# A change to a kernel

A Trainium2 kernel in raw Bass. Each change is traced through the code before it is run; then its result is given, and at the end why.

## The inputs

The reference program's inputs, by name, type and shape:

~~~text
x: float32 [1250, 128]
src: int32 [20000]
dst: int32 [20000]
edge_attr_50: float32 [20000, 50]
edge_weight: float32 [20000]
L0_gnn_f_w0: float32 [50, 128]
L0_gnn_f_b0: float32 [128]
L0_gnn_f_w1: float32 [128, 128]
L0_gnn_f_b1: float32 [128]
L0_gnn_f_w2: float32 [128, 128]
L0_gnn_f_b2: float32 [128]
L0_gnn_f_w3: float32 [128, 128]
L0_gnn_f_b3: float32 [128]
L0_gnn_lin1_w: float32 [128, 128]
L0_gnn_lin2_w: float32 [128, 128]
L0_gnn_lin2_b: float32 [128]
L0_gnn_lin_w: float32 [128, 128]
L0_gnn_lin_b: float32 [128]
~~~

## The kernel

This version passes the check below. Parts that the changes do not touch are left out, as marked.

~~~python
from contextlib import ExitStack
import concourse.bass as bass
from concourse import mybir
NODES, EDGES, FEAT, EDGE_FEAT = 1250, 20000, 128, 50
CUTOFF = 10.0
PI = 3.141592653589793
LN_EPS = 1e-5
TILE = 125
TILES = EDGES // TILE
TILES_PER_GROUP = 4
GROUP = TILE * TILES_PER_GROUP
GROUPS = EDGES // GROUP
PAIRS = GROUPS // 2
PAIR_TILES = 2 * TILES_PER_GROUP
ROWS = 128
NODE_CHUNKS = -(-NODES // ROWS)
NODES_PAD = NODE_CHUNKS * ROWS
FULL_CHUNKS = NODES // ROWS
REST = NODES - FULL_CHUNKS * ROWS
WINDOW = 64
MAX_PASSES = -(-NODES // WINDOW)
LAST_WINDOW = 2 * WINDOW
AGG_COLS = NODES + LAST_WINDOW
ODD_BASE = 64
RAW_GROUPS = 2
LN_STEPS = 8
GATHER_SLOTS = 8
TURN_PAIRS = 4
TURNS = PAIRS // TURN_PAIRS
LAST_TURN = TURNS - 1
LOAD_TURNS = PAIRS // 2
PICK_TILE = TILES_PER_GROUP - 1
FIRST_PICK = 3
PICKS = PAIRS - 1 - FIRST_PICK
def gathers_of(g):
    return TILES_PER_GROUP - (g % 2 and FIRST_PICK <= g // 2 < PAIRS - 1)
def uses_through(k):
    return k // TURN_PAIRS + (k % TURN_PAIRS > 0)
def gnn_layer(nc, lin1_xT, x_nodes, srcT, edge_tables, picked_src, dst_groups, edge_attrT, w_mlp, w_node, biases, row_b3, out):
    fp32 = mybir.dt.float32
    int32 = mybir.dt.int32
    bf16 = mybir.dt.bfloat16
    fp16 = mybir.dt.float16
    ALU = mybir.AluOpType
    ACT = mybir.ActivationFunctionType
    AX_X = mybir.AxisListType.X
    GELU = ACT.Gelu_apprx_tanh
    with ExitStack() as ctx:
        def sb(name, shape, dt=fp32):
            return ctx.enter_context(nc.sbuf_tensor(name, shape, dt))
        def sem(name):
            return ctx.enter_context(nc.semaphore(name))
        lin1_xT_sb = sb("lin1_xT_sb", [FEAT, FEAT + NODES_PAD])
        w_mlp_sb = sb("w_mlp_sb", [FEAT, 4, FEAT])
        w_node_sb = sb("w_node_sb", [FEAT, 2, FEAT])
        biases_sb = sb("biases_sb", [FEAT, 5])
        row_b3_sb = sb("row_b3_sb", [TILE, FEAT])
        xT_biased = sb("xT_biased", [FEAT, NODES_PAD])
        x_redo = sb("x_redo", [FEAT, LAST_WINDOW])
        xf_sb = sb("xf_sb", [ROWS, NODE_CHUNKS, FEAT])
        xf_dram = nc.dram_tensor("xf_dram", [NODES, FEAT], fp32, kind="Internal").ap()
        tables = sb("tables", [ROWS, 2, TILES], int32)
        dst_f = sb("dst_f", [TILE, TILES])
        dst_rel = sb("dst_rel", [TILE, TILES])
        clamped = sb("clamped", [TILE, TILES])
        cosine = sb("cosine", [TILE, TILES])
        inside = sb("inside", [TILE, TILES])
        not_above = sb("not_above", [TILE, TILES])
        half_cos = sb("half_cos", [TILE, TILES])
        cut = sb("cut", [TILE, TILES])
        half_pi = sb("half_pi", [TILE, 1])
        act_scratch = sb("act_scratch", [TILE, 2])
        dstg_i = sb("dstg_i", [GROUPS, GROUP], int32)
        dstg_f = sb("dstg_f", [GROUPS, GROUP])
        lo_hi = sb("lo_hi", [GROUPS, 2])
        ident = sb("ident", [ROWS, ROWS])
        ones = sb("ones", [GROUPS, ROWS])
        diag = sb("diag", [GROUPS, 2, GROUPS])
        iota_i = sb("iota_i", [ROWS, MAX_PASSES * WINDOW], int32)
        iota_f = sb("iota_f", [ROWS, MAX_PASSES * WINDOW])
        lo_row = sb("lo_row", [1, GROUPS])
        last_lo = sb("last_lo", [ROWS, 1])
        last_hi = sb("last_hi", [1, 1])
        last_span = sb("last_span", [1, 1])
        spans = sb("spans", [1, GROUPS])
        max_span = sb("max_span", [1, 1])
        pass_needed = sb("pass_needed", [1, MAX_PASSES])
# ... lines 88 to 104 left out
        messages = sb("messages", [TILE, 4, TILES_PER_GROUP, FEAT])
        hit = sb("hit", [TILE, PAIR_TILES, WINDOW])
        onehot = sb("onehot", [TILE, 2, PAIR_TILES, WINDOW])
        hit_last = sb("hit_last", [TILE, PAIR_TILES, LAST_WINDOW])
        onehot_last = sb("onehot_last", [TILE, PAIR_TILES, LAST_WINDOW])
        aggT = sb("aggT", [FEAT, AGG_COLS])
        picked_i = sb("picked_i", [1, PICKS * TILE], int32)
# ... lines 112 to 117 left out
        nodeT = sb("nodeT", [FEAT, NODES_PAD])
        redoT = sb("redoT", [FEAT, LAST_WINDOW])
        stats = sb("stats", [ROWS, NODE_CHUNKS + 1, 6])
        mean_var = sb("mean_var", [ROWS, NODE_CHUNKS + 1, 2])
# ... lines 122 to 125 left out
        normed = sb("normed", [ROWS, NODE_CHUNKS, FEAT])
        normed_redo = sb("normed_redo", [LAST_WINDOW, FEAT])
        def bank(name):
            return ctx.enter_context(nc.psum_tensor(name, [128, 512], fp32))
# ... lines 130 to 139 left out
        out_bank = (ps23[1], ps_pick, ps1[0][:, 2 * FEAT:4 * FEAT])
        redo_bank = ps1[1][:, 0:LAST_WINDOW]
        out_redo = ps23[0][0:LAST_WINDOW, 0:FEAT]
        columns_bank = ps_agg[0:TILE, LAST_WINDOW:LAST_WINDOW + WINDOW]
        cut_from = LAST_WINDOW + WINDOW
        cut_bank = ps_agg[0:TILE, cut_from:cut_from + TILES]
        last_columns = ps_agg[0:TILE, cut_from + TILES:cut_from + TILES + LAST_WINDOW]
        def out_rows_of(c):
            k = c // 4
            return out_bank[k][:, (c - 4 * k) * FEAT:(c - 4 * k + 1) * FEAT]
# ... lines 150 to 170 left out
        edge_loaded = [sem(f"edge_loaded_{s}") for s in range(2)]
        loads_drained = sem("loads_drained")
        raw_landed = [sem(f"raw_landed_{g}") for g in range(RAW_GROUPS)]
        raw_turned = sem("raw_turned")
# ... lines 175 to 178 left out
        xf_stored = sem("xf_stored")
        out_stored = sem("out_stored")
        consts_ready = sem("consts_ready")
        diag_ready = sem("diag_ready")
# ... lines 183 to 201 left out
        scatter_done = sem("scatter_done")
        agg_added = sem("agg_added")
        last_landed = [sem(f"last_landed_{t}") for t in range(TILES_PER_GROUP)]
        last_message = sem("last_message")
        columns_copied = sem("columns_copied")
        copies_begun = sem("copies_begun")
        raw_used = sem("raw_used")
        gather_landed = [sem(f"gather_landed_{s}") for s in range(GATHER_SLOTS)]
        x_biased = sem("x_biased")
        pass_closed = sem("pass_closed")
        redo_normed = sem("redo_normed")
        stats_seen = sem("stats_seen")
        node2_done = sem("node2_done")
        node_gelu_done = sem("node_gelu_done")
        node3_done = sem("node3_done")
        ln_step = sem("ln_step")
        var_done = sem("var_done")
        std_done = sem("std_done")
        shift_done = sem("shift_done")
        normed_done = [sem(f"normed_done_{k}") for k in range(3)]
        message_credit = GATHER_SLOTS
        agg_credit = 2
        bias4_credit = 2
        close_credit = 3
        block = ctx.enter_context(nc.Block())
        @block.sync
        def _(sp):
            def load_edges(pair, slot):
                for b in range(2):
                    sp.dma_start(edge_in[b * ODD_BASE:b * ODD_BASE + EDGE_FEAT, slot, :],
                                 edge_attrT[bass.ds(pair, 1), b, :, :].rearrange("o f e -> (o f) e"))\
                        .then_inc(edge_loaded[slot], 16)
            sp.dma_start(src_idx[:, :], srcT).then_inc(src_loaded, 16)
            sp.dma_start(lin1_xT_sb[:, 0:x_split], lin1_xT[:, 0:x_split]).then_inc(x_first_loaded, 16)
            sp.dma_start(lin1_xT_sb[:, x_split:FEAT + NODES], lin1_xT[:, x_split:FEAT + NODES])\
                .then_inc(x_second_loaded, 16)
            sp.dma_start(tables[:, :, :], edge_tables).then_inc(tables_loaded, 16)
            load_edges(0, 0)
            load_edges(1, 1)
            xf_rows = xf_dram[0:FULL_CHUNKS * ROWS, :].rearrange("(c p) f -> p c f", p=ROWS)
            for k, (c0, c1) in enumerate(chunk_cuts):
                sp.wait_ge(xf_copied, k + 1)
                full = min(c1, FULL_CHUNKS)
                sp.dma_start(xf_rows[:, c0:full, :], xf_sb[:, c0:full, :]).then_inc(xf_stored, 16)
            sp.dma_start(xf_dram[FULL_CHUNKS * ROWS:NODES, :], xf_sb[0:REST, FULL_CHUNKS, :]).then_inc(xf_stored, 16)
            sp.wait_ge(passes_ready, 1)
            passes = sp.value_load(passes_i[0:1, 0:1], min_val=1, max_val=MAX_PASSES)
            sp.wait_ge(last_base_ready, 1)
            out_rows = out[0:FULL_CHUNKS * ROWS, :].rearrange("(c p) f -> p c f", p=ROWS)
            with sp.Fori(0, passes) as r:
                redo_row = sp.value_load(redo_col[0:1, bass.ds(r, 1)], min_val=0, max_val=NODES - LAST_WINDOW)
                with sp.Fori(0, LOAD_TURNS) as j:
                    next_even = sp.snap((j * 2 + 2) % PAIRS)
                    next_odd = sp.snap((j * 2 + 3) % PAIRS)
                    sp.wait_ge(l1_done, r * GROUPS + j * 4 + 2)
                    load_edges(next_even, 0)
                    sp.wait_ge(l1_done, r * GROUPS + j * 4 + 4)
                    load_edges(next_odd, 1)
                for k, (c0, c1) in enumerate(pieces):
                    sp.wait_ge(normed_done[k], r + 1)
                    full = min(c1, FULL_CHUNKS)
                    sp.dma_start(out_rows[:, c0:full, :], normed[:, c0:full, :]).then_inc(out_stored, 16)
                sp.dma_start(out[FULL_CHUNKS * ROWS:NODES, :], normed[0:REST, FULL_CHUNKS, :]).then_inc(out_stored, 16)
                sp.wait_ge(redo_normed, r + 1)
                sp.wait_ge(out_stored, r * 80 + 64)
                sp.sem_inc(pass_closed, 1)
                sp.dma_start(out[bass.ds(redo_row, LAST_WINDOW), :], normed_redo[:, :]).then_inc(out_stored, 16)
            for q in range(2):
                sp.wait_ge(edge_loaded[q], passes * (32 * LOAD_TURNS) + 32)
                sp.sem_inc(loads_drained, 1)
            sp.wait_ge(out_stored, passes * 80)
            sp.sem_inc(loads_drained, 1)
        @block.gpsimd
        def _(pool):
            nc.gpsimd.iota(iota_i[:, :], pattern=[[1, MAX_PASSES * WINDOW]], base=0, channel_multiplier=0)\
                .then_inc(consts_ready, 1)
            nc.gpsimd.memset(ones[:, :], 1.0).then_inc(consts_ready, 1)
            nc.gpsimd.memset(ident[:, :], 0.0).then_inc(consts_ready, 1)
            nc.gpsimd.iota(node_ids_i[:, :], pattern=[[ROWS, NODE_CHUNKS]], base=0, channel_multiplier=1)\
                .then_inc(consts_ready, 1)
            pool.wait_ge(consts_ready, 4)
            nc.gpsimd.affine_select(out=ident[:, :], in_=ident[:, :], compare_op=ALU.not_equal, fill=1.0,
                                    base=0, pattern=[[-1, ROWS]], channel_multiplier=1).then_inc(consts_ready, 1)
            pool.wait_ge(src_loaded, 16)
            for g in range(RAW_GROUPS):
                for t in range(TILES_PER_GROUP):
                    tile = g * TILES_PER_GROUP + t
                    nc.gpsimd.indirect_dma_start(
                        out=raw_x[:, g, t, :], out_offset=None, in_=x_nodes[:, :],
                        in_offset=bass.IndirectOffsetOnAxis(ap=src_idx[:, tile:tile + 1], axis=0),
                    ).then_inc(raw_landed[g], 16)
            pool.wait_ge(passes_ready, 1)
            passes = pool.value_load(passes_i[0:1, 0:1], min_val=1, max_val=MAX_PASSES)
            pool.wait_ge(xf_stored, 64)
            with pool.Fori(0, passes) as r:
                for g in range(RAW_GROUPS, GROUPS):
                    b = g % GATHER_SLOTS
                    ahead = g - (GATHER_SLOTS - 1) - (GATHER_SLOTS if g // 2 == TURN_PAIRS else 0)
                    pool.wait_ge(message_done, r * GROUPS + (message_credit + ahead))
                    pool.sem_inc(group_begun, 1)
                    for t in range(gathers_of(g)):
                        tile = g * TILES_PER_GROUP + t
                        nc.gpsimd.indirect_dma_start(
                            out=gathered[0:TILE, b, t, :], out_offset=None, in_=xf_dram[:, :],
                            in_offset=bass.IndirectOffsetOnAxis(ap=src_idx[0:TILE, tile:tile + 1], axis=0),
                        ).then_inc(gather_landed[b] if g < GROUPS - 1 else last_landed[t], 16)
        @block.scalar
        def _(act):
            act.dma_start(dstg_i[:, :], dst_groups).then_inc(groups_loaded, 16)
            act.dma_start(w_mlp_sb[:, :, :], w_mlp).then_inc(w_loaded, 16)
            act.dma_start(biases_sb[:, :], biases).then_inc(w_loaded, 16)
            act.dma_start(row_b3_sb[:, :], row_b3.to_broadcast((TILE, FEAT))).then_inc(w_loaded, 16)
            act.dma_start(picked_i[:, :], picked_src).then_inc(picked_loaded, 16)
            act.wait_ge(clamped_ready, 2)
            nc.scalar.activation(cosine[:, :], clamped[:, :], ACT.Sin, bias=half_pi[:, 0:1],
                                 scale=-PI / CUTOFF).then_inc(cosine_ready, 1)
            for k, (c0, c1) in enumerate(chunk_cuts):
                act.wait_ge(xf_product, k + 1)
                nc.scalar.activation(xf_sb[:, c0:c1, :], xf_bank[k][:, 0:(c1 - c0) * FEAT]
                                     .rearrange("p (c f) -> p c f", f=FEAT), ACT.Copy).then_inc(xf_copied, 1)
            nc.scalar.activation(act_scratch[:, 0:1], half_pi[:, 0:1], GELU)
            act.dma_start(w_node_sb[:, :, :], w_node).then_inc(late_loaded, 16)
            def gelu(out_ap, in_ap, layer, done):
                if layer is None:
                    nc.scalar.activation(out_ap, in_ap, GELU).then_inc(done, 1)
                else:
                    nc.scalar.activation(out_ap, in_ap, GELU, bias=biases_sb[:, layer:layer + 1]).then_inc(done, 1)
            act.wait_ge(w_loaded, 48)
            def gelu1(before, p, b):
                act.wait_ge(l1_done, before * (2 * TURN_PAIRS) + (2 * p + b + 1))
                gelu(h1[:, b, :], ps1[b][:, 0:GROUP], 0, act1_done)
            def gelu2(before, p, b):
                act.wait_ge(l2_done, before * (2 * TURN_PAIRS) + (2 * p + b + 1))
                gelu(h2[:, b, :], ps23[b][:, 0:GROUP], 1, act2_done)
            def gelu3(before, p, b):
                act.wait_ge(l3_done, before * (2 * TURN_PAIRS) + (2 * p + b + 1))
                gelu(h3[:, b, :], ps23[b][:, 0:GROUP], 2, act3_done)
            def gelu4(before, p, b):
                act.wait_ge(bias4_done, before * (2 * TURN_PAIRS) + (2 * p + b + bias4_credit + 1))
                slot = (2 * p + b) % 4
                gelu(h4[:, slot, :, :], pre4[:, slot, :, :], None, act4_done)
            def copy_raw(r, g):
                act.wait_ge(raw_turned, r * RAW_GROUPS + g + 1)
                nc.scalar.activation(raw_xT[:, g, :], ps_raw[g][:, :], ACT.Copy).then_inc(raw_copied, 1)
# ... lines 346 to 348 left out
            act.wait_ge(passes_ready, 1)
            passes = act.value_load(passes_i[0:1, 0:1], min_val=1, max_val=MAX_PASSES)
            with act.Fori(0, passes) as r:
                first = r * TURNS
                gelu2(first, 0, 0)
# ... lines 354 to 358 left out
                def pair(before, p):
                    gelu4(before, p - 1, 0)
                    gelu2(before, p, 0)
                    gelu2(before, p, 1)
                    gelu4(before, p - 1, 1)
                    gelu1(before, p + 1, 0)
                    gelu1(before, p + 1, 1)
                    if p == 1:
                        copy_raw(r, 0)
                        copy_raw(r, 1)
                    elif p == 3:
                        nc.scalar.activation(xT_biased[:, :], xT_sb, ACT.Identity, bias=biases_sb[:, 4:5])\
                            .then_inc(x_biased, 1)
                        act.wait_ge(last_base_ready, 1)
                        redo = act.value_load(redo_col[0:1, bass.ds(r, 1)], min_val=0, max_val=NODES - LAST_WINDOW)
                        nc.scalar.activation(x_redo[:, :], lin1_xT_sb[:, bass.ds(redo + FEAT, LAST_WINDOW)], ACT.Identity,
                                             bias=biases_sb[:, 4:5]).then_inc(x_biased, 1)
                    gelu3(before, p, 0)
                    gelu3(before, p, 1)
# ... lines 378 to 385 left out
                def node_gelu(k):
                    n0, n1 = pieces[k][0] * ROWS, pieces[k][1] * ROWS
                    act.wait_ge(node2_done, r * 4 + (k + 1))
                    gelu(nodeT[:, n0:n1], node_bank[k][:, 0:n1 - n0], 3, node_gelu_done)
                def root(k, c0, c1):
                    act.wait_ge(var_done, r * 4 + (k + 1))
                    nc.scalar.activation(std[:, c0:c1].rearrange("p (c o) -> p c o", o=1), mean_var[:, c0:c1, 1:2],
                                         ACT.Sqrt, bias=eps[:, 0:1]).then_inc(std_done, 1)
                node_gelu(0)
# ... lines 395 to 405 left out
                act.wait_ge(node2_done, r * 4 + 4)
                gelu(redoT[:, :], redo_bank, 3, node_gelu_done)
                nc.scalar.activation(act_scratch[:, 1:2], half_pi[:, 0:1], ACT.Sqrt)
                root(3, NODE_CHUNKS, NODE_CHUNKS + 1)
                act.sem_inc(pass_closed, 1)
        @block.tensor
        def _(pe):
            pe.wait_ge(pad_zeroed, 1)
            for k, (c0, c1) in enumerate(chunk_cuts):
                if k == 0:
                    pe.wait_ge(x_first_loaded, 16)
                if k == 1:
                    pe.wait_ge(x_second_loaded, 16)
                for c in range(c0, c1):
                    last = nc.tensor.matmul(xf_bank[k][:, (c - c0) * FEAT:(c - c0 + 1) * FEAT],
                                            xT_sb[:, c * ROWS:(c + 1) * ROWS], lin1_sb, start=True, stop=True)
                last.then_inc(xf_product, 1)
            pe.wait_ge(consts_ready, 5)
            pe.wait_ge(diag_ready, 2)
            nc.tensor.matmul(ps_agg[:, 0:2 * GROUPS], ones[0:GROUPS, :],
                             diag[:, :, :].rearrange("p a g -> p (a g)"), start=True, stop=True).then_inc(rows_ready, 1)
            pe.wait_ge(w_loaded, 48)
            def layer1(loads, slot):
                pe.wait_ge(edge_loaded[slot], loads)
                for b in range(2):
                    rows = slice(b * ODD_BASE, b * ODD_BASE + EDGE_FEAT)
                    nc.tensor.matmul(ps1[b][:, 0:GROUP], w0[b], edge_in[rows, slot, :],
                                     start=True, stop=True).then_inc(l1_done, 1)
            layer1(32, 0)
            pe.wait_ge(passes_ready, 1)
            passes = pe.value_load(passes_i[0:1, 0:1], min_val=1, max_val=MAX_PASSES)
            with pe.Fori(0, passes) as r:
                def layer2(before, p, b):
                    pe.wait_ge(act1_done, before * (2 * TURN_PAIRS) + (2 * p + b + 1))
                    nc.tensor.matmul(ps23[b][:, 0:GROUP], w_mlp_sb[:, 1, :], h1[:, b, :],
                                     start=True, stop=True).then_inc(l2_done, 1)
                def layer3(before, p, b):
                    pe.wait_ge(act2_done, before * (2 * TURN_PAIRS) + (2 * p + b + 1))
                    nc.tensor.matmul(ps23[b][:, 0:GROUP], w_mlp_sb[:, 2, :], h2[:, b, :],
                                     start=True, stop=True).then_inc(l3_done, 1)
                def layer4(before, p, b):
                    g = before * (2 * TURN_PAIRS) + (2 * p + b)
                    pe.wait_ge(act3_done, g + 1)
                    pe.wait_ge(bias4_done, g + (bias4_credit - 1))
                    for t in range(TILES_PER_GROUP):
                        last = nc.tensor.matmul(ps4[b][0:TILE, t * FEAT:(t + 1) * FEAT],
                                                h3[:, b, t * TILE:(t + 1) * TILE], w_mlp_sb[:, 3, :],
                                                start=True, stop=True)
                    last.then_inc(l4_done, 1)
                def next_layer1(before, p):
                    layer1(before * (16 * TURN_PAIRS) + 32 * ((p + 1) // 2 + 1), (p + 1) % 2)
                def scatter_last(t):
                    b, tile = t // TILES_PER_GROUP, t % TILES_PER_GROUP
                    if t == 0:
                        pe.wait_ge(message_done, r * GROUPS + (GROUPS - 1 + message_credit))
                    elif b == 1 and tile < TILES_PER_GROUP - 1:
                        pe.wait_ge(last_message, r * (TILES_PER_GROUP - 1) + tile + 1)
                    elif b == 1:
                        pe.wait_ge(message_done, r * GROUPS + (GROUPS + message_credit))
                    ins = nc.tensor.matmul(ps_agg[:, 0:LAST_WINDOW], messages[:, 2 + b, tile, :], onehot_last[:, t, :],
                                           start=(t == 0), stop=(t == PAIR_TILES - 1))
                    if t == PAIR_TILES - 1:
                        ins.then_inc(scatter_done, 2)
                def scatter(before, p, b):
                    g, slot = before * (2 * TURN_PAIRS) + (2 * p + b), (2 * p + b) % 4
                    pe.wait_ge(message_done, g + (message_credit + 1))
                    pe.wait_ge(agg_added, before * (2 * TURN_PAIRS) + (2 * p + agg_credit))
                    for t in range(TILES_PER_GROUP):
                        last = nc.tensor.matmul(ps_agg[:, b * WINDOW:(b + 1) * WINDOW], messages[:, slot, t, :],
                                                onehot[:, p % 2, b * TILES_PER_GROUP + t, :],
                                                start=(t == 0), stop=(t == TILES_PER_GROUP - 1))
                    last.then_inc(scatter_done, 1)
                def turn_raw(g):
                    pe.wait_ge(raw_landed[g], 16 * TILES_PER_GROUP)
                    pe.wait_ge(agg_added, r * GROUPS + agg_credit)
                    pe.wait_ge(message_done, r * GROUPS + message_credit)
                    for t in range(TILES_PER_GROUP):
                        last = nc.tensor.matmul(ps_raw[g][:, t * ROWS:(t + 1) * ROWS], raw_x[:, g, t, :], ident[:, :],
                                                start=True, stop=True)
                    last.then_inc(raw_turned, 1)
                def lin1_raw(g):
                    pe.wait_ge(raw_copied, r * RAW_GROUPS + g + 1)
                    for t in range(TILES_PER_GROUP):
                        last = nc.tensor.matmul(ps_raw[g][:, t * FEAT:(t + 1) * FEAT],
                                                raw_xT[:, g, t * ROWS:(t + 1) * ROWS], lin1_sb, start=True, stop=True)
                    last.then_inc(raw_product, 1)
                def spread_pick_row(before, turn, p):
                    pe.wait_ge(picked_cast, r + 1)
                    pe.wait_ge(message_done, before * (2 * TURN_PAIRS) + (2 * p + message_credit))
                    nc.tensor.matmul(ps_pick[:, 3 * FEAT:3 * FEAT + TILE], ones_row[:, :],
                                     picked_f[0:1, bass.ds(turn * (TURN_PAIRS * TILE) + (p - FIRST_PICK) * TILE, TILE)],
                                     start=True, stop=True).then_inc(pick_row_done, 1)
                def pick_rows(turn, p):
                    pe.wait_ge(pick_ready, r * PICKS + turn * TURN_PAIRS + (p - FIRST_PICK + 1))
                    for c in range(NODE_CHUNKS):
                        last = nc.tensor.matmul(ps_pick[0:TILE, 0:3 * FEAT], pick[:, c, :],
                                                xf_parts[:, c, :, :].rearrange("p a f -> p (a f)"),
                                                start=(c == 0), stop=(c == NODE_CHUNKS - 1))
                    last.then_inc(pick_done, 1)
                def add_residual(k):
                    c0, c1 = pieces[k]
                    for c in range(c0, c1):
                        nc.tensor.matmul(out_rows_of(c), xT_biased[:, c * ROWS:(c + 1) * ROWS], ident[:, :],
                                         start=(c == c0), stop=False)
                def pair(before, turn, p, prologue):
                    if p == 1:
                        pe.wait_ge(parts_ready, 1)
                    layer4(before, p - 1, 0)
                    layer2(before, p, 0)
                    layer4(before, p - 1, 1)
                    layer2(before, p, 1)
                    next_layer1(before, p)
                    if p == 1:
                        turn_raw(0)
                        turn_raw(1)
                    elif p == 2:
                        lin1_raw(0)
                        lin1_raw(1)
                    elif p - 2 >= FIRST_PICK or not prologue:
                        pick_rows(turn, p - 2)
                    layer3(before, p, 0)
                    if p >= 2:
                        scatter(before, p - 2, 0)
                    layer3(before, p, 1)
                    if p - 1 >= FIRST_PICK or not prologue:
                        spread_pick_row(before, turn, p - 1)
                    if p >= 2:
                        scatter(before, p - 2, 1)
                pe.wait_ge(pass_closed, r * 3 + close_credit)
                first = r * TURNS
                layer2(first, 0, 0)
                layer2(first, 0, 1)
                next_layer1(first, 0)
                layer3(first, 0, 0)
                layer3(first, 0, 1)
                for p in range(1, 2 * TURN_PAIRS):
                    pair(first, 0, p, True)
                with pe.Fori(1, LAST_TURN) as j:
                    for p in (4, 5, 6, 7):
                        pair(r * TURNS + j, j, p, False)
                last = r * TURNS + LAST_TURN
                pick_rows(LAST_TURN, 2)
                layer4(last, 3, 0)
                pe.wait_ge(late_loaded, 16)
                pe.wait_ge(x_biased, r * 2 + 2)
                pe.wait_ge(last_base_ready, 1)
                redo = pe.value_load(redo_col[0:1, bass.ds(r, 1)], min_val=0, max_val=NODES - LAST_WINDOW)
                pe.wait_ge(act3_done, r * GROUPS + GROUPS)
                add_residual(0)
                scatter(last, 2, 0)
                layer4(last, 3, 1)
                scatter(last, 2, 1)
                add_residual(1)
                pe.wait_ge(agg_added, r * GROUPS + (GROUPS - 2 + agg_credit))
                pe.wait_ge(act1_done, r * GROUPS + (GROUPS + 2))
                def lin2(k):
                    n0, n1 = pieces[k][0] * ROWS, pieces[k][1] * ROWS
                    nc.tensor.matmul(node_bank[k][:, 0:n1 - n0], w_node_sb[:, 0, :], aggT[:, n0:n1],
                                     start=True, stop=True).then_inc(node2_done, 1)
                def lin(k):
                    c0, c1 = pieces[k]
                    pe.wait_ge(node_gelu_done, r * 4 + (k + 1))
                    if k == 2:
                        add_residual(2)
                    for c in range(c0, c1):
                        last = nc.tensor.matmul(out_rows_of(c), nodeT[:, c * ROWS:(c + 1) * ROWS], w_node_sb[:, 1, :],
                                                start=False, stop=(c == c1 - 1))
                    last.then_inc(node3_done, 1)
                lin2(0)
                lin2(1)
                lin2(2)
                lin(0)
                lin(1)
                lin(2)
                for t in range(TILES_PER_GROUP):
                    scatter_last(t)
                nc.tensor.matmul(out_redo, x_redo[:, :], ident[:, :], start=True, stop=False)
                for t in range(TILES_PER_GROUP, PAIR_TILES):
                    scatter_last(t)
                pe.wait_ge(agg_added, r * GROUPS + (GROUPS + agg_credit))
                nc.tensor.matmul(redo_bank, w_node_sb[:, 0, :], aggT[:, bass.ds(redo, LAST_WINDOW)],
                                 start=True, stop=True).then_inc(node2_done, 1)
                pe.wait_ge(node_gelu_done, r * 4 + 4)
                nc.tensor.matmul(out_redo, redoT[:, :], w_node_sb[:, 1, :], start=False, stop=True).then_inc(node3_done, 1)
        @block.vector
        def _(dve):
            steps = [0]
            def chain(ins):
                steps[0] += 1
                ins.then_inc(setup_step, 1)
                dve.wait_ge(setup_step, steps[0])
            nc.vector.memset(xT_sb[:, NODES:NODES_PAD], 0.0).then_inc(pad_zeroed, 1)
            nc.vector.memset(half_pi[:, :], PI / 2).then_inc(clamped_ready, 1)
            nc.vector.memset(eps[:, :], LN_EPS).then_inc(pass_closed, close_credit)
            nc.vector.memset(h4[:, 0, 0, :], 0.0).then_inc(message_done, message_credit)
            nc.vector.memset(h4[:, 1, 0, :], 0.0).then_inc(bias4_done, bias4_credit)
            chain(nc.vector.memset(aggT[:, :], 0.0))
            dve.wait_ge(groups_loaded, 16)
            chain(nc.vector.tensor_copy(dstg_f[:, :], dstg_i[:, :]))
            nc.vector.tensor_reduce(lo_hi[:, 0:1], dstg_f[:, :], axis=AX_X, op=ALU.min)
            chain(nc.vector.tensor_reduce(lo_hi[:, 1:2], dstg_f[:, :], axis=AX_X, op=ALU.max))
            dve.wait_ge(consts_ready, 5)
            nc.vector.tensor_scalar(diag[:, 0, :], ident[0:GROUPS, 0:GROUPS], lo_hi[:, 0:1], None, ALU.mult).then_inc(diag_ready, 1)
            nc.vector.tensor_scalar(diag[:, 1, :], ident[0:GROUPS, 0:GROUPS], lo_hi[:, 1:2], None, ALU.mult).then_inc(diag_ready, 1)
            dist = tables[0:TILE, 1, :].bitcast(fp32)
            dve.wait_ge(tables_loaded, 16)
            nc.vector.tensor_scalar(clamped[:, :], dist, 0.0, CUTOFF, ALU.max, ALU.min).then_inc(clamped_ready, 1)
            nc.vector.tensor_copy(iota_f[:, :], iota_i[:, :])
            nc.vector.tensor_copy(dst_f[:, :], tables[0:TILE, 0, :])
            nc.vector.tensor_scalar(not_above[:, :], dist, CUTOFF, None, ALU.is_le)
            chain(nc.vector.tensor_scalar(inside[:, :], dist, 0.0, 0.5, ALU.is_ge, ALU.mult))
            nc.vector.tensor_copy(node_ids[:, :], node_ids_i[:, :])
            dve.wait_ge(rows_ready, 1)
            starts = iota_f[0:1, :].rearrange("p (w n) -> p w n", n=WINDOW)[:, :, 0:1]
            nc.vector.tensor_copy(lo_row[:, :], ps_agg[0:1, 0:GROUPS])
            nc.vector.tensor_reduce(last_lo[:, :], ps_agg[:, GROUPS - 2:GROUPS], axis=AX_X, op=ALU.min)
            chain(nc.vector.tensor_reduce(last_hi[:, :], ps_agg[0:1, 2 * GROUPS - 2:2 * GROUPS], axis=AX_X, op=ALU.max))
            nc.vector.tensor_tensor(spans[:, 0:GROUPS - 2], ps_agg[0:1, GROUPS:2 * GROUPS - 2], lo_row[:, 0:GROUPS - 2],
                                    ALU.subtract)
            chain(nc.vector.tensor_tensor(last_span[:, :], last_hi[:, :], last_lo[0:1, :], ALU.subtract))
            chain(nc.vector.tensor_scalar(spans[:, GROUPS - 2:GROUPS], last_span[:, :].to_broadcast((1, 2)),
                                          float(WINDOW) / LAST_WINDOW, None, ALU.mult))
            chain(nc.vector.tensor_reduce(max_span[:, :], spans[:, :], axis=AX_X, op=ALU.max))
            chain(nc.vector.tensor_scalar(pass_needed[:, :], starts.rearrange("p w o -> p (w o)"), max_span[:, 0:1],
                                          None, ALU.is_le))
            chain(nc.vector.tensor_reduce(passes_f[:, :], pass_needed[:, :], axis=AX_X, op=ALU.add))
            nc.vector.tensor_copy(passes_i[:, :], passes_f[:, :]).then_inc(passes_ready, 1)
            dve.wait_ge(xf_copied, 3)
            xf_whole = [xf_bank[k][:, 0:(c1 - c0) * FEAT].rearrange("p (c f) -> p c f", f=FEAT)
                        for k, (c0, c1) in enumerate(chunk_cuts)]
            parts = [[xf_parts[:, c0:c1, part, :] for c0, c1 in chunk_cuts] for part in range(3)]
            for k in range(3):
                last = nc.vector.tensor_copy(parts[0][k], xf_whole[k])
            chain(last)
            for k in range(3):
                last = nc.vector.tensor_tensor(xf_whole[k], xf_whole[k], parts[0][k], ALU.subtract)
            chain(last)
            for k in range(3):
                last = nc.vector.tensor_copy(parts[1][k], xf_whole[k])
            chain(last)
            for k in range(3):
                last = nc.vector.tensor_tensor(parts[2][k], xf_whole[k], parts[1][k], ALU.subtract)
            last.then_inc(parts_ready, 1)
            chain(nc.vector.tensor_tensor(
                base_raw[:, :, :], starts.to_broadcast((1, MAX_PASSES, GROUPS)),
                ps_agg[0:1, 0:GROUPS].rearrange("p (o g) -> p o g", o=1).to_broadcast((1, MAX_PASSES, GROUPS)),
                ALU.add))
            nc.vector.tensor_scalar(base_col[:, :], base_raw[:, :, :].rearrange("p w g -> p (w g)"), float(NODES),
                                    None, ALU.min)
            chain(nc.vector.tensor_scalar(last_base_raw[:, :], starts.rearrange("p w o -> p (w o)"),
                                          float(LAST_WINDOW) / WINDOW, last_lo[0:1, 0:1], ALU.mult, ALU.add))
            nc.vector.tensor_scalar(last_col[:, :], last_base_raw[:, :], float(NODES), None, ALU.min)
            nc.vector.tensor_scalar(redo_col[:, :], last_base_raw[:, :], float(NODES - LAST_WINDOW), None, ALU.min)\
                .then_inc(last_base_ready, 1)
            first_last = TILES - PAIR_TILES
# ... lines 661 to 671 left out
            dve.wait_ge(passes_ready, 1)
            passes = dve.value_load(passes_i[0:1, 0:1], min_val=1, max_val=MAX_PASSES)
            dve.wait_ge(w_loaded, 48)
            with dve.Fori(0, passes) as r:
                nodes = iota_f[0:TILE, bass.ds(r * WINDOW, WINDOW)]
                columns = columns_bank.rearrange("p (o n) -> p o n", o=1).to_broadcast((TILE, PAIR_TILES, WINDOW))
                def add_bias4(before, p, b):
                    dve.wait_ge(l4_done, before * (2 * TURN_PAIRS) + (2 * p + b + 1))
                    nc.vector.tensor_tensor(
                        pre4[:, (2 * p + b) % 4, :, :], ps4[b][0:TILE, :].rearrange("p (t f) -> p t f", f=FEAT),
                        row_b3_sb[:, :].rearrange("p (o f) -> p o f", o=1).to_broadcast((TILE, TILES_PER_GROUP, FEAT)),
                        ALU.add).then_inc(bias4_done, 1)
                def weigh_onehot(turn, p):
                    tiles = bass.ds(turn * (TURN_PAIRS * PAIR_TILES) + p * PAIR_TILES, PAIR_TILES)
                    dst = dst_rel[:, tiles].rearrange("p (t o) -> p t o", o=1).to_broadcast((TILE, PAIR_TILES, WINDOW))
                    factor = cut_bank[:, tiles].rearrange("p (t o) -> p t o", o=1).to_broadcast((TILE, PAIR_TILES, WINDOW))
                    nc.vector.tensor_tensor(hit[:, :, :], dst, columns, ALU.is_equal).then_inc(hit_done, 1)
                    dve.wait_ge(hit_done, r * (PAIRS - 1) + turn * TURN_PAIRS + (p + 1))
                    return nc.vector.tensor_tensor(onehot[:, p % 2, :, :], hit[:, :, :], factor, ALU.mult)
                def message(before, p, b, rows_of_x):
                    dve.wait_ge(act4_done, before * (2 * TURN_PAIRS) + (2 * p + b + 1))
                    slot = (2 * p + b) % 4
                    return nc.vector.tensor_tensor(messages[:, slot, :, :], h4[:, slot, :, :], rows_of_x, ALU.mult)
                def message_raw(g):
                    dve.wait_ge(raw_product, r * RAW_GROUPS + g + 1)
                    return message(first, 0, g, ps_raw[g][0:TILE, :].rearrange("p (t f) -> p t f", f=FEAT))
                def columns_to_psum():
                    dve.wait_ge(raw_used, r + 1)
                    dve.sem_inc(copies_begun, 1)
                    nc.vector.tensor_copy(columns_bank, nodes).then_inc(columns_copied, 1)
                    nc.vector.tensor_copy(cut_bank, cut[:, :]).then_inc(columns_copied, 1)
                    pass_start = iota_f[0:TILE, bass.ds(r * WINDOW, 1)]
                    nc.vector.tensor_scalar(last_columns, iota_f[0:TILE, 0:LAST_WINDOW], pass_start, pass_start,
                                            ALU.add, ALU.add).then_inc(columns_copied, 1)
                    dve.wait_ge(columns_copied, r * 3 + 3)
                last_tiles = slice(TILES - PAIR_TILES, TILES)
                last_shape = (TILE, PAIR_TILES, LAST_WINDOW)
                def hit_last_pair():
                    nc.vector.tensor_tensor(
                        hit_last[:, :, :], dst_rel[:, last_tiles].rearrange("p (t o) -> p t o", o=1).to_broadcast(last_shape),
                        last_columns.rearrange("p (o n) -> p o n", o=1).to_broadcast(last_shape), ALU.is_equal)\
                        .then_inc(hit_last_done, 1)
                def weigh_last_pair():
                    dve.wait_ge(hit_last_done, r + 1)
                    nc.vector.tensor_tensor(
                        onehot_last[:, :, :], hit_last[:, :, :],
                        cut_bank[:, last_tiles].rearrange("p (t o) -> p t o", o=1).to_broadcast(last_shape), ALU.mult)
                def landed(slot, turn, p, per_use, per_pass, extra):
                    dve.wait_ge(gather_landed[slot],
                                r * (per_use * per_pass + extra) + turn * per_use + (per_use * uses_through(p) + extra))
                def message_even(before, turn, p):
                    slot = 2 * p % GATHER_SLOTS
                    landed(slot, turn, p, 64, TURNS - (p % TURN_PAIRS == 0), 0)
                    message(before, p, 0, gathered[0:TILE, slot, :, :]).then_inc(message_done, 1)
                def sum_pick(turn, p, slot):
                    number = r * PICKS + turn * TURN_PAIRS + (p - FIRST_PICK + 1)
                    dve.wait_ge(pick_done, number)
                    nc.vector.tensor_reduce(
                        gathered[0:TILE, slot, PICK_TILE, :].rearrange("p (f o) -> p f o", o=1),
                        ps_pick[0:TILE, 0:3 * FEAT].rearrange("p (a f) -> p f a", f=FEAT),
                        axis=AX_X, op=ALU.add).then_inc(pick_summed, 1)
                    dve.wait_ge(pick_summed, number)
                def message_odd(before, turn, p, picked):
                    slot = (2 * p + 1) % GATHER_SLOTS
                    if picked:
                        sum_pick(turn, p, slot)
                    landed(slot, turn, p, 48, TURNS - (p % TURN_PAIRS in (0, TURN_PAIRS - 1)),
                           16 if 0 < p % TURN_PAIRS < FIRST_PICK else 0)
                    message(before, p, 1, gathered[0:TILE, slot, :, :]).then_inc(message_done, 1)
                def message_last(before, t):
                    if t == 0:
                        dve.wait_ge(act4_done, before * (2 * TURN_PAIRS) + 2 * TURN_PAIRS)
                    dve.wait_ge(last_landed[t], r * 16 + 16)
                    ins = nc.vector.tensor_tensor(messages[:, 3, t, :], h4[:, 3, t, :],
                                                  gathered[0:TILE, GATHER_SLOTS - 1, t, :], ALU.mult)
                    if t < TILES_PER_GROUP - 1:
                        ins.then_inc(last_message, 1)
                    else:
                        ins.then_inc(message_done, 1)
                def build_pick(turn, p):
                    dve.wait_ge(pick_row_done, r * PICKS + turn * TURN_PAIRS + (p - FIRST_PICK + 1))
                    row = ps_pick[:, 3 * FEAT:3 * FEAT + TILE].rearrange("p (o e) -> p o e", o=1)\
                        .to_broadcast((ROWS, NODE_CHUNKS, TILE))
                    ids = node_ids[:, :].rearrange("p (c o) -> p c o", o=1).to_broadcast((ROWS, NODE_CHUNKS, TILE))
                    nc.vector.tensor_tensor(pick[:, :, :], row, ids, ALU.is_equal).then_inc(pick_ready, 1)
                def add_windows(before, p):
                    cols = [dve.value_load(base_col[0:1, bass.ds(before * (2 * TURN_PAIRS) + (2 * p + b), 1)], min_val=0, max_val=NODES)
                            for b in range(2)]
                    for b in range(2):
                        dve.wait_ge(scatter_done, before * (2 * TURN_PAIRS) + (2 * p + 2))
                        dve.wait_ge(agg_added, before * (2 * TURN_PAIRS) + (agg_credit + 2 * p + b))
                        window = aggT[:, bass.ds(cols[b], WINDOW)]
                        nc.vector.tensor_tensor(window, window, ps_agg[:, b * WINDOW:(b + 1) * WINDOW], ALU.add).then_inc(agg_added, 1)
                def pair(before, turn, p, prologue):
                    add_bias4(before, p - 1, 0)
                    add_bias4(before, p - 1, 1)
                    if p == 2:
                        message_raw(0).then_inc(raw_used, 1)
                        columns_to_psum()
                        weigh_onehot(turn, 0).then_inc(message_done, 1)
                        message_raw(1).then_inc(message_done, 1)
                    else:
                        weigh_onehot(turn, p - 2)
                        if prologue and p == 4:
                            hit_last_pair()
                        elif prologue and p == 5:
                            weigh_last_pair()
                        message_even(before, turn, p - 2)
                        message_odd(before, turn, p - 2, p - 2 >= FIRST_PICK or not prologue)
                    if p - 1 >= FIRST_PICK or not prologue:
                        build_pick(turn, p - 1)
                    add_windows(before, p - 2)
# ... lines 784 to 789 left out
                for p in range(2, 2 * TURN_PAIRS):
                    pair(first, 0, p, True)
                with dve.Fori(1, LAST_TURN) as j:
                    for p in (4, 5, 6, 7):
                        pair(r * TURNS + j, j, p, False)
                last = r * TURNS + LAST_TURN
                weigh_onehot(LAST_TURN, 2)
                message_even(last, LAST_TURN, 2)
                add_bias4(last, 3, 0)
                message_odd(last, LAST_TURN, 2, True)
                add_bias4(last, 3, 1)
                add_windows(last, 2)
                col = dve.value_load(last_col[0:1, bass.ds(r, 1)], min_val=0, max_val=NODES)
                ln = [0]
                def ln_chain(ins):
                    ln[0] += 1
                    ins.then_inc(ln_step, 1)
                    dve.wait_ge(ln_step, r * LN_STEPS + ln[0])
                def variance(k, c0, c1):
                    dve.wait_ge(node3_done, r * 4 + (k + 1))
                    for c in range(c0, c1):
                        ins = nc.vector.bn_stats(stats[:, c, :], out_redo if c == NODE_CHUNKS else out_rows_of(c))
                    ln_chain(ins)
                    dve.sem_inc(stats_seen, 1)
                    for c in range(c0, c1):
                        ins = nc.vector.bn_aggr(mean_var[:, c, :], stats[:, c, :])
                    ins.then_inc(var_done, 1)
                def invert(k, c0, c1):
                    dve.wait_ge(std_done, r * 4 + (k + 1))
                    ln_chain(nc.vector.reciprocal(rstd[:, c0:c1], std[:, c0:c1]))
                def negate_mean(c0, c1):
                    nc.vector.scalar_tensor_tensor(
                        shift[:, c0:c1].rearrange("p (c o) -> p c o", o=1), mean_var[:, c0:c1, 0:1], -1.0,
                        rstd[:, c0:c1].rearrange("p (c o) -> p c o", o=1), ALU.mult, ALU.mult).then_inc(shift_done, 1)
                def normalise(c):
                    return nc.vector.tensor_scalar(normed[:, c, :], out_rows_of(c),
                                                   mean_var[:, c, 0:1], rstd[:, c:c + 1], ALU.subtract, ALU.mult)
# ... lines 827 to 841 left out
                dve.wait_ge(agg_added, r * GROUPS + (GROUPS - 2 + agg_credit))
                window = aggT[:, bass.ds(col, LAST_WINDOW)]
                nc.vector.tensor_tensor(window, window, ps_agg[:, 0:LAST_WINDOW], ALU.add).then_inc(agg_added, 2)
                normalise(6)
                normalise(7).then_inc(normed_done[1], 1)
# ... lines 847 to 849 left out
                invert(3, NODE_CHUNKS, NODE_CHUNKS + 1)
                nc.vector.tensor_scalar(normed_redo[:, :], out_redo, mean_var[:, NODE_CHUNKS, 0:1],
                                        rstd[:, NODE_CHUNKS:NODE_CHUNKS + 1], ALU.subtract, ALU.mult)\
                    .then_inc(redo_normed, 1)
                dve.sem_inc(pass_closed, 1)
                assert ln[0] == LN_STEPS
_INS = ["lin1_xT", "x_nodes", "srcT", "edge_tables", "picked_src", "dst_groups", "edge_attrT", "w_mlp", "w_node", "biases",
        "row_b3"]
def kernel(**inputs):
# ... lines 859 to 863 left out
    def per_edge(a):
        return np.pad(a.reshape(TILES, TILE).T, ((0, ROWS - TILE), (0, 0)))
# ... lines 866 to 879 left out
    }
    nc = bacc.Bacc("TRN2", target_bir_lowering=False, num_devices=1)
    arrays, args = {}, []
    for name in _INS:
        a = np.ascontiguousarray(data[name])
        arrays[f"in_{name}"] = a
        args.append(nc.dram_tensor(f"in_{name}", a.shape, mybir.dt.from_np(a.dtype), kind="ExternalInput").ap())
    args.append(nc.dram_tensor("out_0", (NODES, FEAT), mybir.dt.float32, kind="ExternalOutput").ap())
# ... lines 888 to 891 left out
~~~

## The check

Each version is built for the chip and then run in the instruction-level simulator with its race detector on. The run must end, and the outputs must be finite and agree with the reference within bounds. A version can fail by a data race, a semaphore race, a deadlock, NaN or inf, wrong values, a read of memory that it has not written, or a refusal by the build. The simulator fills memory that was never written with NaN and refuses most reads of bytes that still belong to an earlier tile. The race detector takes semaphore waits and drains, with what follows from them, as order. Queue order serves between TensorE's matmuls and transposes, except in the row-tile case below; on another engine it does not order a compute instruction's write after an earlier compute instruction's read, whatever the distance. It also counts as data races, when nothing orders them, two engines on one PSUM bank and 32-partition quadrant, reads included; two matmuls from different row tiles of one tiling mode into one bank and quadrant; and two Pool instructions in which different Q7 cores both read or both write the same 16 partitions, the cores being counted from each operand's start partition. A wait on an engine's compute instruction covers its earlier compute instructions. Most reads of SBUF or PSUM bytes last written under another tensor's name are refused, padding included.

## Change 1, to the kernel above

~~~diff
--- before.py
+++ after.py
@@ -264,13 +264,12 @@
                 sp.dma_start(out[FULL_CHUNKS * ROWS:NODES, :], normed[0:REST, FULL_CHUNKS, :]).then_inc(out_stored, 16)
                 sp.wait_ge(redo_normed, r + 1)
                 sp.wait_ge(out_stored, r * 80 + 64)
+                sp.dma_start(out[bass.ds(redo_row, LAST_WINDOW), :], normed_redo[:, :]).then_inc(out_stored, 16)
+                sp.wait_ge(out_stored, r * 80 + 80)
                 sp.sem_inc(pass_closed, 1)
-                sp.dma_start(out[bass.ds(redo_row, LAST_WINDOW), :], normed_redo[:, :]).then_inc(out_stored, 16)
             for q in range(2):
                 sp.wait_ge(edge_loaded[q], passes * (32 * LOAD_TURNS) + 32)
                 sp.sem_inc(loads_drained, 1)
-            sp.wait_ge(out_stored, passes * 80)
-            sp.sem_inc(loads_drained, 1)
         @block.gpsimd
         def _(pool):
             nc.gpsimd.iota(iota_i[:, :], pattern=[[1, MAX_PASSES * WINDOW]], base=0, channel_multiplier=0)\
~~~

### Trace

1. The diff has two hunks, both on the sync queue.
 - In the pass loop, the `out[bass.ds(redo_row, LAST_WINDOW), :]` store moves ahead of `sp.sem_inc(pass_closed, 1)`, and a new `sp.wait_ge(out_stored, r * 80 + 80)` stands between them. It touches `normed_redo`, `out`, `out_stored`, `pass_closed`.
 - After the loop, `sp.wait_ge(out_stored, passes * 80)` and a third `sp.sem_inc(loads_drained, 1)` are removed. No buffer, bank or shape changes.

2. Count of `out_stored`. Each pass issues three stores over `pieces`, one store for the rest rows, and the redo store: 5 * 16 = 80. At r = 0 the four stores bring it to 64, the wait for 64 passes, the redo store brings it to 80, and the new wait for 80 passes. At r = 1 the values are 144 and 160; at r = 19, the largest possible, 1584 and 1600. The threshold equals the total ever issued by that point, so it is reachable and met only by every increment.

3. Could the new wait be met by different increments? All `out_stored` increments printed come from sync stores. The next pass's stores are issued after the new wait in program order, so no later store can fill the count. The Trainium skill's DMA page says that only the full count of 16 per transfer means that all data landed; waiting for the complete sum gives that. The older wait `r * 80 + 64` becomes cleaner too: previously the redo store of pass r could still be in flight while pass r + 1 counted. No semaphore race appears.

4. Is there a cycle through `pass_closed`? Tensor waits `pass_closed >= r * 3 + close_credit`. The memset of `eps` gives 3, and each pass adds one from sync, scalar and vector. Pass 0 needs 3, pass 1 needs 6, pass 19 needs 60. The sync increment now needs the redo store to land. That store needs `redo_normed >= r + 1` and `out_stored >= r * 80 + 64`, both produced inside pass r: vector increments `redo_normed` before its own `pass_closed` increment, and the four stores depend on `normed_done`. None needs pass r + 1. The increment is later but never blocked.

5. Can another engine's early increment of pass r + 1 replace the delayed sync one? Scalar's second `pass_closed` increment comes after `node2_done >= r * 4 + 4` of that pass, which tensor gives only after its gate. Vector's comes after `node3_done`, also behind the gate. So 3r + 3 still requires sync's. Some lines of scalar and vector are left out; the counts they could compare with are unchanged.

6. Does the moved store read `normed_redo` safely? Its order after the write is `sp.wait_ge(redo_normed, r + 1)`, still ahead. In `out`, its rows overlap rows stored by the four earlier DMAs; the wait for 64 * 1 at r = 0, and 144 at r = 1, still precedes it. Against pass r + 1, the new wait orders the old redo write before the next stores to `out`, and through `pass_closed` before the next overwrite of `normed_redo`. Order is added only.

7. Register use: `redo_row` is loaded at the top of the pass and is used after the inner `Fori`, as a store offset. The instructions between do not rewrite it. The expression `r * 80 + 80` is a linear loop expression of the same form as `r * 80 + 64`.

8. Removed tail: does anything lose its last wait? With passes = 1 the removed threshold is 80, equal to the in-loop one at r = 0; with 20 it is 1600, equal at r = 19. `passes` is at least 1, so the loop wait runs. The final output is therefore landed before sync leaves the loop.

9. Does anybody wait for a third `loads_drained`? The ends of the gpsimd, scalar, tensor and vector blocks are printed, and none waits on it. A wait in a left-out stretch inside the per-pass bodies or before them could not be met before the change either, since sync raises it only after all its passes. The two `edge_loaded` waits remain: `32 * 10` per pass plus 32, against the two initial loads and ten per slot per pass, 352 at passes = 1. Both are followed by their own increments.

10. Weighing: no fault was found. The riskiest new access is the redo store now gating `pass_closed`; it closes with `sp.wait_ge(out_stored, r * 80 + 80)`, whose count is exact and whose producers all lie within the same pass or earlier ones. The cost is a little time at each pass boundary. The forecast is that the version passes.

Verdict before the run: it passes the check (chance of passing: 96 in 100).

### Result

The version passed the check. It also gave the right result on a Trainium2 chip.

## Why change 1 passed

A near version failed with a data race:

~~~text
RaceCondition: Single-core race (core 0)
WRITE(out_0) without proper synchronization with prior op WRITE(out_0) that updates out_stored to 80, but this WRITE only waited on out_stored >= 64. Both are SDMA packets (numbered per (queue, engine) ring, over the whole run, in the order their producers registered them): prior is packets on HWDGE queue of SP (qSPDynamicHW) engines 0,1,2,3,4,5,6,7,8,9,10,11,12,13,14,15 (#56 on engine 0); current is packets on HWDGE queue of SP (qSPDynamicHW) engines 0,1,2,3,4,5,6,7,8,9,10,11,12,13 (#100 on engine 0): the two DMAs spray these bytes over their engines differently (or the simulator does not kno [cut]
[cut]
~~~

From that version to this one (the hunks that bear on the fault; 4 others are left out):

~~~diff
--- before.py
+++ after.py
@@ -18,7 +18,7 @@
 FULL_CHUNKS = NODES // ROWS
 REST = NODES - FULL_CHUNKS * ROWS
-WINDOW = 32
+WINDOW = 64
 MAX_PASSES = -(-NODES // WINDOW)
-LAST_WINDOW = 4 * WINDOW
+LAST_WINDOW = 2 * WINDOW
 AGG_COLS = NODES + LAST_WINDOW
 ODD_BASE = 64
@@ -265,11 +265,10 @@
                 sp.wait_ge(redo_normed, r + 1)
                 sp.wait_ge(out_stored, r * 80 + 64)
+                sp.dma_start(out[bass.ds(redo_row, LAST_WINDOW), :], normed_redo[:, :]).then_inc(out_stored, 16)
+                sp.wait_ge(out_stored, r * 80 + 80)
                 sp.sem_inc(pass_closed, 1)
-                sp.dma_start(out[bass.ds(redo_row, LAST_WINDOW), :], normed_redo[:, :]).then_inc(out_stored, 16)
             for q in range(2):
                 sp.wait_ge(edge_loaded[q], passes * (32 * LOAD_TURNS) + 32)
                 sp.sem_inc(loads_drained, 1)
-            sp.wait_ge(out_stored, passes * 80)
-            sp.sem_inc(loads_drained, 1)
         @block.gpsimd
         def _(pool):
~~~

The place that could break is the boundary between passes: the redo store of pass r writes `out`, and the stores of pass r + 1 write overlapping rows. The message states the rule: a later write to `out_0` needs a wait that covers the earlier one. The Trainium skill's DMA page agrees that two DMAs on one queue are not ordered and that only a wait on the completion semaphore orders them.

In the near version the redo store of pass 0 raises `out_stored` to 80, but the last wait before the next pass's stores was for 64. The current write uses engines 0 to 13. The rest store has 1250 − 1152 = 98 rows, and 14 is the largest divisor up to 16, so it is likely that store in pass 1.

Here `sp.wait_ge(out_stored, r * 80 + 80)` waits for that 80. As it precedes `sp.sem_inc(pass_closed, 1)`, it also keeps `normed_redo` from being overwritten in flight.

The kernel before the change had the same order of lines and passed. Likely `passes` is 1 there with `WINDOW = 64`, while `WINDOW = 32` needed at least two; the pass count is not printed. The new version on inputs with several passes: not run.

The trace in hindsight. The forecast was right. Step 6 holds the point that matters with several passes: the new wait orders the redo write before the next pass's stores and before `normed_redo` is rewritten. If `passes` is 1, this run did not test it.

Step 1 is false in "The diff has two hunks": it has one hunk, with two places changed in it.

Step 3 is false in "The older wait `r * 80 + 64` becomes cleaner too": at r = 1 it asks for 144, exactly the 80 + 64 issued by then, so it already needed every increment, the old redo store's included. The gap lay at the stores issued before that wait.

The other counts hold: 1584 and 1600 at r = 19, 60 for `pass_closed`, 352 for `edge_loaded`. Step 2's three `pieces` and step 5's `node3_done` wait for the redo rest partly on left-out lines. The result settles step 9's doubt over the third `loads_drained`.

To carry over. When a store on the sync queue is issued last in a loop body, check that the next trip's overlapping stores, and the signal that frees its source buffer, come after a wait that covers that store, such as one for its own full increment, even if the test inputs may run the loop only once.
